# A change to a kernel

A Trainium2 kernel in raw Bass. Each change is traced through the code before it is run; then its result is given, and at the end why.

## The inputs

From the reference program:

~~~python
kernel_name = 'mk_conv_attn_hybrid_d2_conv_nchw768_r4_b6fe8a'
~~~

The reference program's inputs, by name, type and shape:

~~~text
x: float32 [4, 192, 16, 16]
L0_conv_w1: float32 [2, 8, 24, 24]
L0_conv_b1: float32 [2, 8, 24]
L0_conv_w2: float32 [2, 8, 24, 24]
L0_conv_b2: float32 [2, 8, 24]
L1_attn_w_qkv: float32 [192, 576]
L1_attn_b_qkv: float32 [576]
L1_attn_w_proj: float32 [192, 192]
L1_attn_b_proj: float32 [192]
L1_ffn_w_gate: float32 [192, 16]
L1_ffn_expert_bias: float32 [16]
L1_ffn_wg: float32 [16, 192, 384]
L1_ffn_wu: float32 [16, 192, 384]
L1_ffn_wd: float32 [16, 384, 192]
L1_ffn_swg: float32 [192, 384]
L1_ffn_swu: float32 [192, 384]
L1_ffn_swd: float32 [384, 192]
~~~

## The kernel

This version passes the check below. Parts that the changes do not touch are left out, as marked.

~~~python
from contextlib import ExitStack
import numpy as np
import concourse.bass as bass
from concourse import mybir
F32 = mybir.dt.float32
BF16 = mybir.dt.bfloat16
F16 = mybir.dt.float16
F32R = mybir.dt.float32r
I32 = mybir.dt.int32
U32 = mybir.dt.uint32
ALU = mybir.AluOpType
ACT = mybir.ActivationFunctionType
AX = mybir.AxisListType
B, C, H, W = 4, 192, 16, 16
N = H * W
TOK = B * N
NT = TOK // 128
CH = C // 2
WF = W // 2 + 1
MODES = H * WF
MA = 80
MB = MODES - MA
BLK = 24
GC = 2 * BLK
GROUPS = C // GC
IM = 64
LAMBDA = 0.01
HEADS, HD = 12, 16
HPT = HEADS // 2
SCALE = HD ** -0.5
E, TOPK, FF = 16, 2, 384
FC = FF // 128
TILE = 128
TILES = (TOK * TOPK + E * (TILE - 1)) // TILE
SLOTS = TILES * TILE
GU = 2 * 2 * FF
DN = FC * C
EXTRA = 11300
LATE = 14
EPS = 1e-5
HALVES = (range(0, NT // 2), range(NT // 2, NT))
NORM_PARTS = (range(0, NT - 2), range(NT - 2, NT))
WQ = 4 * 128 + C
BIAS_SET = 5
MEMBER_STEP = 5 + 2 * NT + 3
def constants():
# ... lines 47 to 59 left out
    f = np.concatenate([
        forward.reshape(2, 128, 2 * MODES).transpose(1, 0, 2).reshape(128, -1),
        np.eye(128),
        np.tile(np.arange(128), (128, 1)),
# ... lines 64 to 66 left out
        np.tile(128 * np.arange(32), (128, 1)),
    ], 1).astype(np.float32)
    before = (p[:, None] < p[None, :]) * 1.0
# ... lines 70 to 72 left out
F_FWD = 0
F_IDENT = F_FWD + 2 * 2 * MODES
F_IOTA = F_IDENT + 128
F_INV = F_IOTA + 128
F_TOKEN = F_INV + 3 * N
F_MASK = F_TOKEN + NT * TOPK
F_TILE0 = F_MASK + HPT
F_ALL = F_TILE0 + 32
def program(nc, a, out):
    ctx = ExitStack()
    with ctx:
        def sb(name, shape, dt=F32):
            return ctx.enter_context(nc.sbuf_tensor(name, shape, dt))
        def sem(name):
            return ctx.enter_context(nc.semaphore(name))
        xhat_rows = nc.dram_tensor("xhat_rows", [TOK, C], F32).ap()
        slot_rows = nc.dram_tensor("slot_rows", [SLOTS, C], F32).ap()
# ... lines 90 to 98 left out
        before, ones, upto = cb[:, 0:128], cb[:, 128:256], cb[0:E, 256:256 + E]
        down_all = sb("down_all", [128, E * DN])
        shared_gu = sb("shared_gu", [128, GU])
        shared_dn = sb("shared_dn", [128, DN])
        tok = sb("tok", [128, NT, C])
        tok_b = sb("tok_b", [128, NT, C])
        with nc.sbuf_tensor("rounded", [128, E * GU + EXTRA], F32R) as rounded:
            pass
        main = sb("main", [128, E * GU + EXTRA])
        at = [(E - LATE) * GU]
        def carve(cols, start=None):
            at[0] = (at[0] if start is None else start) + cols
            assert at[0] <= E * GU + EXTRA, at[0]
            return main[:, at[0] - cols:at[0]]
        def carve_r(cols):
            carve(cols)
            return rounded[:, at[0] - cols:at[0]]
# ... lines 116 to 126 left out
        spectral_end = at[0]
        wgate = sb("wgate", [128, 2, E])
        carve(0, E * GU)
        xT = [carve_r(B * 2 * N).rearrange("p (b k n) -> p b k n", b=B, k=2) for _ in range(2)]
# ... lines 131 to 155 left out
        bproj = carve(C)
        x2T = carve(B * 2 * N, E * GU).rearrange("p (b k n) -> p b k n", b=B, k=2)
        xhat2 = carve(NT * C).rearrange("p (t c) -> p t c", t=NT)
        assert at[0] <= after_xT
# ... lines 160 to 189 left out
        xgT = carve(2 * 256).rearrange("p (s k n) -> p s k n", s=2, k=2)
        silu = carve(2 * FF).rearrange("p (s f) -> p s f", s=2)
        assert at[0] <= after_xT
        hidden = carve(2 * FF, temporary).rearrange("p (s f) -> p s f", s=2)
        hiddenT = carve(FF)
        y_out = carve(2 * C).rearrange("p (s c) -> p s c", s=2)
        y_back = carve(NT * TOPK * C, 0).rearrange("p (t k c) -> p t k c", t=NT, k=TOPK)
# ... lines 197 to 199 left out
        bank = [ctx.enter_context(nc.psum_tensor(f"bank{i}", [128, 512], F32)) for i in range(8)]
        names = """ld_fwd ld_const ld_w1 ld_w2 ld_res ld_attn ld_qkv ld_shared ld_experts ld_late
        zeroed w_zeroed w_split bias_zeroed eps_set negated
        spec_done spec_act spec_dve hid_done hid_ready y_done y_clipped y_ready img_done img_ready
        tok_done tok_ready tok_b_ready stats_ready mv_ready std_ready rstd_ready xhat_ready
        xT_done xT_high xT_low qk_done v_done q_high q_low k_high k_low k_masked_pool k_masked_dve v_ready smax_done smax_ready rT_done qmax_ready
        st_done exp_ready pv_done recip_ready den_ready norm_ready proj_done attn_ready
        stats2 mv2 std2 rstd2 xhat2_ready xhat2_stored x2T_done x2T_ready
        logits_done exp_logit_ready route rank_done count_done base_done end_done inv_done
        padded_ready ended_ready onehot_ready expert_ready slot_token_ready
        sg_done su_done silu_s_ready hid_s_ready shared_done shared_ready
        xg_done xgT_ready gate_done up_done silu_ready hidden_ready hT_done hT_ready down_done y_out_ready
        mixed half_mixed outT_done outT_ready stored""".split()
        S = {n: sem(n) for n in names}
        ld_pix = [sem(f"ld_pix{b}") for b in range(B)]
        gathered = [sem(f"gathered{p}") for p in range(2)]
        y_stored = [sem(f"y_stored{p}") for p in range(2)]
        back = [sem(f"back{i}") for i in range(NT)]
        block = ctx.enter_context(nc.Block())
        def one_head_keys(engine, b, part, t):
            return engine.tensor_tensor(k_sb[part][:, b % 2, t], k_all[part][:, t, :].bitcast(F32).unsqueeze(1).broadcast_to([128, HPT, N]),
                                        mask.unsqueeze(2).broadcast_to([128, HPT, N]), ALU.mult)
        def shared_banks(u):
            return ((0, 2), (1, 3), (6, 7))[u % FC]
        def max_bank(n):
            return bank[2 + n % 3 if n < 12 else n % 2][:, :]
        def max_units(b, u):
            upto = lambda v: max(0, min(12, -(-12 * (v - 3) // 7)))
            return range(upto(u), upto(u + 1)) if b + 1 < B else range(0)
        def spectrum_units():
            for pair in range(2):
                for b in range(2 * pair, 2 * pair + 2):
                    yield bank[(3 * pair + b % 2) % 4][0:MA, 0:2 * C], y_low[0:MA, b].rearrange("p q r c -> p (q r c)")
                yield bank[(3 * pair + 2) % 4][:, 0:2 * C], y_high[:, 2 * pair:2 * pair + 2, :].rearrange("p b c -> p (b c)")
        def load_pixels(queue, b):
            queue.dma_start(pix[:, b, 0:2 * C].rearrange("p (k c) -> p k c", k=2),
                            a["x"][b].rearrange("c h w -> (c h w)").rearrange("(k p c) -> p k c", k=2, p=128)).then_inc(ld_pix[b], 16)
        def load_blocks(queue, dst, src, sem):
            for k in range(2):
                i, o = slice(BLK * k, BLK * k + BLK), slice(BLK * k, BLK * k + BLK)
                im = slice(IM + BLK * k, IM + BLK * k + BLK)
                block_k = src.rearrange("r (q k) i o -> k r i q o", k=2)[k]
                for r in range(2):
                    queue.dma_start(dst[i, :, r, o], block_k[r]).then_inc(sem, 16)
                    queue.dma_start(dst[im, :, 1 - r, o], block_k[r]).then_inc(sem, 16)
        @block.sync
        def _(sp):
            sp.dma_start(fwd, a["tables_f32"][:, F_FWD:F_IDENT].rearrange("p (k m) -> p k m", k=2)).then_inc(S["ld_fwd"], 16)
            for b in (1, 3):
                load_pixels(sp, b)
            sp.wait_ge(S["zeroed"], 3)
            load_blocks(sp, w2, a["w2"], S["ld_w2"])
            sp.dma_start(w2[GC:GC + 1, :, :, :], a["b2"].rearrange("r n o -> r (n o)").rearrange("r (q c) -> q r c", c=GC).unsqueeze(0)).then_inc(S["ld_w2"], 16)
            sp.dma_start(cf[:, F_IDENT:], a["tables_f32"][:, F_IDENT:]).then_inc(S["ld_const"], 16)
            sp.dma_start(cb[:, :], a["tables_bf16"]).then_inc(S["ld_attn"], 16)
            sp.dma_start(x_res, a["x"].rearrange("b c h w -> (b c h w)")
                         .rearrange("(q p f) -> p q f", q=2, p=128)).then_inc(S["ld_res"], 16)
            sp.wait_ge(S["w_zeroed"], 3)
            for m in range(2):
                for k in range(2):
                    sp.dma_start(wqkv_raw[0:CH, k, 256 * m:256 * m + 256].rearrange("p (t n) -> p t n", t=2)[:, :, 0:CH],
                                 a["w_qkv"][k * CH:(k + 1) * CH, m * C:(m + 1) * C].rearrange("p (t n) -> p t n", t=2)).then_inc(S["ld_qkv"], 16)
                sp.dma_start(wqkv_raw[CH:CH + 1, 1, 256 * m:256 * m + 256].rearrange("p (t n) -> p t n", t=2)[:, :, 0:CH],
                             a["b_qkv"][m * C:(m + 1) * C].rearrange("(t n) -> t n", t=2).unsqueeze(0)).then_inc(S["ld_qkv"], 16)
            sp.dma_start(wqkv_raw[0:CH, :, 512:WQ], a["w_qkv"][:, 2 * C:3 * C].rearrange("(k p) n -> p k n", k=2)).then_inc(S["ld_qkv"], 16)
            sp.dma_start(wqkv_raw[CH:CH + 1, 1, 512:WQ], a["b_qkv"][2 * C:3 * C].unsqueeze(0)).then_inc(S["ld_qkv"], 16)
            for r in range(4):
                sp.dma_start(wproj[32 * r:32 * r + HD, :, :],
                             a["w_proj"].rearrange("(j r d) n -> r d j n", r=4, d=HD)[r]).then_inc(S["ld_attn"], 16)
            sp.dma_start(bproj[:, :], a["b_proj"].partition_broadcast(128)).then_inc(S["ld_attn"], 16)
            sp.dma_start(wgate[0:CH, :, :], a["w_gate"].rearrange("(k p) n -> p k n", k=2)).then_inc(S["ld_attn"], 16)
            sp.dma_start(wgate[CH:CH + 1, 1, :], a["expert_bias"].unsqueeze(0)).then_inc(S["ld_attn"], 16)
            sg = shared_gu[0:CH, :].rearrange("p (k f) -> p k f", k=2)
            sp.dma_start(sg[:, :, 0:FF], a["swg"].rearrange("(k p) f -> p k f", k=2)).then_inc(S["ld_shared"], 16)
            sp.dma_start(sg[:, :, FF:], a["swu"].rearrange("(k p) f -> p k f", k=2)).then_inc(S["ld_shared"], 16)
            sp.dma_start(shared_dn[:, :].rearrange("p (k c) -> p k c", k=FC),
                         a["swd"].rearrange("(k p) c -> p k c", k=FC)).then_inc(S["ld_shared"], 16)
            for e in range(E - LATE):
                sp.dma_start(gu_e(e)[:, :, 0:FF], a["wg"][e].rearrange("(k p) f -> p k f", k=2)).then_inc(S["ld_experts"], 16)
                sp.dma_start(gu_e(e)[:, :, FF:], a["wu"][e].rearrange("(k p) f -> p k f", k=2)).then_inc(S["ld_experts"], 16)
            for e in range(E):
                sp.dma_start(dn_e(e), a["wd"][e].rearrange("(k p) c -> p k c", k=FC)).then_inc(S["ld_experts"], 16)
            sp.wait_ge(S["attn_ready"], B)
            sp.wait_ge(S["xhat2_ready"], NT)
            for e in range(E - LATE, E):
                sp.dma_start(gu_e(e)[:, :, 0:FF], a["wg"][e].rearrange("(k p) f -> p k f", k=2)).then_inc(S["ld_late"], 16)
                sp.dma_start(gu_e(e)[:, :, FF:], a["wu"][e].rearrange("(k p) f -> p k f", k=2)).then_inc(S["ld_late"], 16)
            def store(t, p):
                sp.wait_ge(S["y_out_ready"], t + 1)
                sp.dma_start(slot_rows[bass.ds(t * TILE, TILE), :], y_out[:, p, :]).then_inc(y_stored[p], 16)
            with sp.Fori(0, TILES // 2) as i:
                store(2 * i, 0)
                store(2 * i + 1, 1)
            store(TILES - 1, 0)
            for b in range(B):
                sp.wait_ge(S["outT_ready"], b + 1)
                sp.dma_start(out[b].rearrange("(k p) h w -> p k (h w)", k=2), out_T[0:CH, b]).then_inc(S["stored"], 16)
            sp.wait_ge(S["stored"], 16 * B)
        @block.gpsimd
        def _(pool):
            nc.gpsimd.memset(w1, 0.0).then_inc(S["zeroed"], 1)
            nc.gpsimd.memset(b1, 0.0).then_inc(S["zeroed"], 1)
            nc.gpsimd.memset(w2, 0.0).then_inc(S["zeroed"], 1)
            nc.gpsimd.memset(pix[:, :, 2 * C:], 0.0).then_inc(S["zeroed"], 1)
            pool.wait_ge(S["zeroed"], 4)
            nc.gpsimd.memset(b1[32:IM, :], 1.0).then_inc(S["zeroed"], 1)
            pool.wait_ge(S["zeroed"], 5)
            nc.gpsimd.memset(wqkv_raw, 0.0).then_inc(S["w_zeroed"], 1)
            nc.gpsimd.memset(wproj, 0.0).then_inc(S["w_zeroed"], 1)
            pool.wait_ge(S["w_zeroed"], 2)
            nc.gpsimd.memset(wqkv_raw[CH:CH + 1, 1, 256:512].rearrange("p (t n) -> p t n", t=2)[:, :, CH:CH + HPT], 1.0).then_inc(S["w_zeroed"], 1)
            pool.wait_ge(S["w_zeroed"], 3)
            for i, (part, value) in enumerate(((xT[0][CH:, :, :, :], 0.0), (xT[0][CH:CH + 1, :, 1, :], 1.0), (xT[1][CH:, :, :, :], 0.0),
                                               (v_sb, 1.0), (negmax, 0.0))):
                nc.gpsimd.memset(part.bitcast(F32), value).then_inc(S["bias_zeroed"], 1)
                pool.wait_ge(S["bias_zeroed"], i + 1)
            pool.wait_ge(S["tok_ready"], B)
            pool.wait_ge(S["ld_attn"], 8 * 16)
            nc.gpsimd.tensor_tensor(tok_b[:, :, :], tok[:, :, :],
                                    bproj[:, :].unsqueeze(1).broadcast_to([128, NT, C]), ALU.add).then_inc(S["tok_b_ready"], 1)
            for b in range(B):
                if b >= 2:
                    pool.wait_ge(S["st_done"], 12 * (b - 1))
                for part, t in ((0, 0), (1, 0), (1, 1)):
                    pool.wait_ge(S["k_high"] if part == 0 else S["k_low"], b + 1)
                    one_head_keys(nc.gpsimd, b, part, t).then_inc(S["k_masked_pool"], 1)
            pool.wait_ge(S["v_done"], B)
            pool.wait_ge(S["k_masked_pool"], 3 * B)
            nc.gpsimd.memset(x2T[CH:CH + 1, :, :, :], 1.0).then_inc(S["bias_zeroed"], 1)
            for t in range(NT):
                pool.wait_ge(S["xhat2_ready"], t + 1)
                pool.dma_start(xhat_rows[128 * t:128 * t + 128, :], xhat2[:, t, :]).then_inc(S["xhat2_stored"], 16)
            pool.wait_ge(S["xhat2_stored"], 16 * NT)
            pool.wait_ge(S["slot_token_ready"], 1)
            for t in range(TILES):
                if t >= 2:
                    pool.wait_ge(S["xg_done"], t - 1)
                pool.indirect_dma_start(xg[:, t % 2, :], None, xhat_rows,
                                        bass.IndirectOffsetOnAxis(ap=slot_token[:, t:t + 1], axis=0)).then_inc(gathered[t % 2], 16)
            pool.wait_ge(y_stored[0], 16 * ((TILES + 1) // 2))
            pool.wait_ge(y_stored[1], 16 * (TILES // 2))
            for t in range(NT):
                for k in range(TOPK):
                    j = t * TOPK + k
                    pool.indirect_dma_start(y_back[:, t, k, :], None, slot_rows,
                                            bass.IndirectOffsetOnAxis(ap=slot_i[:, j:j + 1].bitcast(U32), axis=0)).then_inc(back[t], 16)
        @block.scalar
        def _(act):
            for b in (0, 2):
                load_pixels(act, b)
            act.wait_ge(S["zeroed"], 5)
            load_blocks(act, w1, a["w1"], S["ld_w1"])
            with nc.allow_non_contiguous_dma(reason="a bias per channel"):
                for r in range(2):
                    act.dma_start(b1[IM * r:IM * r + GC, :], a["b1"][r].rearrange("n o -> (n o)").rearrange("(q p) -> p q", p=GC)).then_inc(S["ld_w1"], 16)
            for b in range(B):
                act.wait_ge(S["spec_done"], 2 * b + 1)
                act.activation(spec[:, 0:2, b * MODES:(b + 1) * MODES],
                               bank[2 * b % 4][:, 0:2 * MODES].rearrange("p (q m) -> p q m", q=2), ACT.Copy).then_inc(S["spec_act"], 1)
            act.wait_ge(S["ld_w1"], 10 * 16)
            for v in range(2 * GROUPS):
                bp, q = v // GROUPS, v % GROUPS
                act.wait_ge(S["hid_done"], v + 1)
                act.activation(hid[:, q, bp * 2 * MODES:(bp + 1) * 2 * MODES],
                               bank[4 + v % 4][:, 0:2 * MODES], ACT.Relu, bias=b1[:, q:q + 1]).then_inc(S["hid_ready"], 1)
            act.wait_ge(S["eps_set"], 1)
            act.activation(warm, eps_col, ACT.Sqrt)
            def token_major(s):
                pair, h = s // 2, s % 2
                act.wait_ge(S["tok_done"], s + 1)
                dst = tok[:, 4 * pair + h:4 * pair + h + 3:2, :].rearrange("p b (g i) -> p b g i", i=3)
                src = bank[s][:, 0:3 * 128].rearrange("p (i b g) -> p b g i", i=3, b=2)
                act.activation(dst, src, ACT.Copy).then_inc(S["tok_ready"], 1)
            def deviations(tiles, mv, std_sem):
                act.wait_ge(S[mv], tiles.stop)
                act.activation(std[:, tiles.start:tiles.stop], meanvar[:, tiles.start:tiles.stop, 1], ACT.Sqrt, bias=eps_col).then_inc(S[std_sem], 1)
            def xT_high(b):
                act.wait_ge(S["xT_done"], b + 1)
                act.activation(xT[0][0:CH, b, :, :], bank[4 + b][0:CH, :].rearrange("p (k n) -> p k n", k=2), ACT.Copy).then_inc(S["xT_high"], 1)
            def high_parts(b):
                act.wait_ge(S["qk_done"], b + 1)
                if b >= 1:
                    act.wait_ge(S["k_masked_pool"], 3 * b)
                    act.wait_ge(S["k_masked_dve"], b)
                act.activation(k_all[0], bank[1][:, :].rearrange("p (t n) -> p t n", t=2), ACT.Copy).then_inc(S["k_high"], 1)
                if b >= 2:
                    act.wait_ge(S["st_done"], 12 * (b - 1))
                act.activation(q_sb[0][:, b % 2], bank[0][:, :].rearrange("p (t n) -> p t n", t=2), ACT.Copy).then_inc(S["q_high"], 1)
            def values(b):
                if b == 0:
                    act.wait_ge(S["bias_zeroed"], BIAS_SET)
                act.wait_ge(S["v_done"], b + 1)
                if b >= 2:
                    act.wait_ge(S["pv_done"], 3 * (b - 1))
                act.activation(v_sb[:, b % 2, :, :, 0:HD],
                               bank[5][:, 0:2 * C].rearrange("p (k h d) -> p k h d", k=2, d=HD), ACT.Copy).then_inc(S["v_ready"], 1)
            def tokens_for_experts(b):
                act.wait_ge(S["x2T_done"], b + 1)
                act.activation(x2T[0:CH, b, :, :], bank[b % 2][0:CH, :].rearrange("p (k n) -> p k n", k=2), ACT.Copy).then_inc(S["x2T_ready"], 1)
            def shared_silu(u):
                act.wait_ge(S["sg_done"], u + 1)
                if u >= 2:
                    act.wait_ge(S["hid_s_ready"], u - 1)
                act.activation(silu_s[u % 2], bank[shared_banks(u)[0]][:, :], ACT.Silu).then_inc(S["silu_s_ready"], 1)
# ... lines 404 to 441 left out
            def columns(t, p):
                act.wait_ge(S["xg_done"], t + 1)
                if not (isinstance(t, int) and t < 2):
                    act.wait_ge(S["up_done"], t - 1)
                act.activation(xgT[0:CH, p, :, :], bank[5][0:CH, 0:256].rearrange("p (k n) -> p k n", k=2), ACT.Copy).then_inc(S["xgT_ready"], 1)
            def gate(t, p):
                act.wait_ge(S["gate_done"], t + 1)
                if not (isinstance(t, int) and t < 2):
                    act.wait_ge(S["hidden_ready"], t - 1)
                act.activation(silu[:, p, :], bank[p][:, 0:FF], ACT.Silu).then_inc(S["silu_ready"], 1)
            def hidden_columns(t):
                act.wait_ge(S["hT_done"], t + 1)
                if not (isinstance(t, int) and t < 1):
                    act.wait_ge(S["down_done"], t)
                act.activation(hiddenT, bank[4][:, 0:FF], ACT.Copy).then_inc(S["hT_ready"], 1)
            def step(t, p):
                if not (isinstance(t, int) and t + 1 >= TILES):
                    gate(t + 1, 1 - p)
                hidden_columns(t)
                if not (isinstance(t, int) and t + 2 >= TILES):
                    columns(t + 2, p)
# ... lines 463 to 478 left out
        def _(dve):
# ... lines 480 to 489 left out
            dve.wait_ge(S["ld_qkv"], 8 * 16)
            for cols, scale in ((slice(0, 256), SCALE), (slice(256, WQ), 1.0)):
                vec.tensor_scalar(wqkv[0][:, :, cols], wqkv_raw[:, :, cols], scale, None, ALU.mult).then_inc(S["w_split"], 1)
            dve.wait_ge(S["w_split"], 2)
            for cols, scale in ((slice(0, 256), SCALE), (slice(256, WQ), 1.0)):
                vec.scalar_tensor_tensor(wqkv[1][:, :, cols], wqkv_raw[:, :, cols], scale, wqkv[0][:, :, cols].bitcast(F32),
                                         ALU.mult, ALU.subtract).then_inc(S["w_split"], 1)
# ... lines 497 to 503 left out
            def add_input(z):
                pair, jj = z // 2, z % 2
                dve.wait_ge(S["img_done"], z + 1)
                vec.tensor_tensor(img[:, pair, 384 * jj:384 * jj + 384], bank[4 + z][:, 0:384],
                                  x_res[:, pair, 384 * jj:384 * jj + 384], ALU.add).then_inc(S["img_ready"], 1)
            def statistics(tiles, sem_stats, sem_mv, ready):
                for t in tiles:
                    ready(t)
                    vec.bn_stats(stats[:, t, :], tok[:, t, :]).then_inc(S[sem_stats], 1)
                for t in tiles:
                    dve.wait_ge(S[sem_stats], t + 1)
                    vec.bn_aggr(meanvar[:, t, :], stats[:, t, :]).then_inc(S[sem_mv], 1)
            def normal(tiles, dst, part, sem_std, sem_rstd, sem_out):
                dve.wait_ge(S[sem_std], part + 1)
                vec.reciprocal(rstd[:, tiles.start:tiles.stop], std[:, tiles.start:tiles.stop]).then_inc(S[sem_rstd], 1)
                dve.wait_ge(S[sem_rstd], part + 1)
                for t in tiles:
                    vec.tensor_scalar(dst[:, t, :], tok[:, t, :], meanvar[:, t, 0:1], rstd[:, t:t + 1],
                                      ALU.subtract, ALU.mult).then_inc(S[sem_out], 1)
            def xT_low(b):
                dve.wait_ge(S["xT_high"], b + 1)
                vec.tensor_tensor(xT[1][0:CH, b, :, :], bank[4 + b][0:CH, :].rearrange("p (k n) -> p k n", k=2),
                                  xT[0][0:CH, b, :, :].bitcast(F32), ALU.subtract).then_inc(S["xT_low"], 1)
            def low_parts(b):
                dve.wait_ge(S["k_high"], b + 1)
                if b >= 1:
                    dve.wait_ge(S["k_masked_pool"], 3 * b)
                vec.tensor_tensor(k_all[1], bank[1][:, :].rearrange("p (t n) -> p t n", t=2), k_all[0].bitcast(F32), ALU.subtract).then_inc(S["k_low"], 1)
                if b >= 2:
                    dve.wait_ge(S["st_done"], 12 * (b - 1))
                one_head_keys(vec, b, 0, 1).then_inc(S["k_masked_dve"], 1)
                dve.wait_ge(S["q_high"], b + 1)
                vec.tensor_tensor(q_sb[1][:, b % 2], bank[0][:, :].rearrange("p (t n) -> p t n", t=2), q_sb[0][:, b % 2].bitcast(F32),
                                  ALU.subtract).then_inc(S["q_low"], 1)
            def maxima(b, units):
                for u in units:
                    n, qh, g6 = 12 * b + u, u // 6, u % 6
                    if b >= 1 and u == 0:
                        dve.wait_ge(S["rT_done"], b)
                    dve.wait_ge(S["smax_done"], n + 1)
                    col = CH + 2 * g6 % HPT
                    vec.tensor_reduce(negmax[:, g6 // 3, qh, col:col + 2], max_bank(n).rearrange("p (h n) -> p h n", h=2),
                                      AX.X, ALU.max, negate=True).then_inc(S["smax_ready"], 1)
            def maxima_to_queries(b):
                dve.wait_ge(S["rT_done"], b + 1)
                dve.wait_ge(S["q_high"], b + 1)
                vec.tensor_copy(q_sb[0][CH:CH + HPT, b % 2], bank[5][CH:CH + HPT, :].rearrange("p (t n) -> p t n", t=2)).then_inc(S["qmax_ready"], 1)
            def normalise(quad):
                b, j, s = quad // 3, quad % 3, quad % 2
                dve.wait_ge(S["pv_done"], quad + 1)
                vec.reciprocal(recip[:, s], bank[6 + s][:, 0:N]).then_inc(S["recip_ready"], 1)
                dve.wait_ge(S["recip_ready"], quad + 1)
                vec.stream_shuffle(den[:, s], recip[:, s], [HD + i % HD for i in range(32)]).then_inc(S["den_ready"], 1)
                dve.wait_ge(S["den_ready"], quad + 1)
                if b >= 2 and j == 0:
                    dve.wait_ge(S["proj_done"], b - 1)
                vec.tensor_tensor(o_sb[:, b % 2, j], bank[6 + s][:, 0:N], den[:, s], ALU.mult).then_inc(S["norm_ready"], 1)
            def add_attention(b):
                dve.wait_ge(S["proj_done"], b + 1)
                if b == 0:
                    dve.wait_ge(S["tok_b_ready"], 1)
                vec.tensor_tensor(tok[:, 2 * b:2 * b + 2, :], tok_b[:, 2 * b:2 * b + 2, :],
                                  bank[5][:, 0:2 * C].rearrange("p (h c) -> p h c", h=2), ALU.add).then_inc(S["attn_ready"], 1)
            for z in range(3):
                add_input(z)
            for half in range(2):
                statistics(HALVES[half], "stats_ready", "mv_ready", lambda t: dve.wait_ge(S["tok_ready"], 2 * (t // 4) + t % 2 + 1))
                normal(HALVES[half], xhat, half, "std_ready", "rstd_ready", "xhat_ready")
                if half == 0:
                    add_input(3)
                    for b in range(2):
# ... lines 575 to 599 left out
            def shared_hidden(u):
                dve.wait_ge(S["silu_s_ready"], u + 1)
                dve.wait_ge(S["su_done"], u + 1)
                if u == FC:
                    dve.wait_ge(S["shared_done"], 2)
                vec.tensor_tensor(hid_s[:, u % FC, :], silu_s[u % 2], bank[shared_banks(u)[1]][:, :], ALU.mult).then_inc(S["hid_s_ready"], 1)
            def shared_rows(u):
                dve.wait_ge(S["shared_done"], u + 1)
                vec.tensor_tensor(tok_b[:, 2 * u:2 * u + 2, :], tok[:, 2 * u:2 * u + 2, :],
                                  bank[7 - u % 2][:, 0:2 * C].rearrange("p (h c) -> p h c", h=2), ALU.add).then_inc(S["shared_ready"], 1)
            steps = [0]
            def step(instruction):
                steps[0] += 1
                instruction.then_inc(S["route"], 1)
                dve.wait_ge(S["route"], steps[0])
            def per_tile(x, n=E):
                return x.unsqueeze(2).broadcast_to([128, NT, n])
            def put(instruction):
                steps[0] += 1
                instruction.then_inc(S["route"], 1)
# ... lines 620 to 668 left out
            def hidden_rows(t, p):
                dve.wait_ge(S["silu_ready"], t + 1)
                dve.wait_ge(S["up_done"], t + 1)
                if not (isinstance(t, int) and t < 2):
                    dve.wait_ge(S["hT_done"], t - 1)
                vec.tensor_tensor(hidden[:, p, :], silu[:, p, :], bank[2 + p][:, 0:FF], ALU.mult).then_inc(S["hidden_ready"], 1)
            def down_rows(t, p, half):
                dve.wait_ge(S["down_done"], t + 1)
                if not (isinstance(t, int) and t < 2):
                    dve.wait_ge(y_stored[p], 16 * half)
                vec.tensor_copy(y_out[:, p, :], bank[6][:, 0:C]).then_inc(S["y_out_ready"], 1)
            def expert_step(t, p, half):
                if not (isinstance(t, int) and t + 1 >= TILES):
                    hidden_rows(t + 1, 1 - p)
                down_rows(t, p, half)
            hidden_rows(0, 0)
            shared_rows(0)
# ... lines 686 to 692 left out
            def mix(t):
                dve.wait_ge(back[t], 16 * TOPK)
                vec.scalar_tensor_tensor(tok[:, t, :], y_back[:, t, 0, :], weight[:, t, 0:1], tok_b[:, t, :], ALU.mult, ALU.add).then_inc(S["half_mixed"], 1)
                dve.wait_ge(S["half_mixed"], t + 1)
                vec.scalar_tensor_tensor(tok_b[:, t, :], y_back[:, t, 1, :], weight[:, t, 1:2], tok[:, t, :], ALU.mult, ALU.add).then_inc(S["mixed"], 1)
# ... lines 698 to 709 left out
        def _(pe):
            mm, tr = nc.tensor.matmul, nc.tensor.transpose
            pe.wait_ge(S["ld_fwd"], 16)
            pe.wait_ge(S["zeroed"], 4)
            for u in range(2 * B):
# ... lines 715 to 719 left out
                for q in range(2):
                    for k in range(2):
                        col = k * C + (2 * (u % 2) + q) * GC
                        for r in range(2):
                            last = mm(bank[u % 4][IM * r:IM * r + IM, q * MODES:(q + 1) * MODES], pix[:, b, col:col + IM],
                                      fwd[:, k, r * MODES:(r + 1) * MODES], start=(k == 0), stop=(k == 1))
                last.then_inc(S["spec_done"], 1)
            pe.wait_ge(S["negated"], 1)
            for v in range(2 * GROUPS):
# ... lines 729 to 731 left out
                if v >= 4:
                    pe.wait_ge(S["hid_ready"], v - 3)
                mm(bank[4 + v % 4][:, 0:2 * MODES], w1[:, q, :, :], spec[:, q, bp * 2 * MODES:(bp + 1) * 2 * MODES],
                   start=True, stop=True).then_inc(S["hid_done"], 1)
            pe.wait_ge(S["negated"], 2)
            pe.wait_ge(S["spec_act"], B)
            pe.wait_ge(S["spec_dve"], B)
            for u, (dst, _) in enumerate(spectrum_units()):
                pair, k = u // 3, u % 3
                pe.wait_ge(S["hid_ready"], GROUPS * (pair + 1))
                if u >= 4:
                    pe.wait_ge(S["y_ready"], u - 3)
                for q in range(GROUPS):
                    if k < 2:
                        m = (2 * pair + k) * MODES
                        last = mm(dst[:, 2 * q * GC:2 * (q + 1) * GC], hid[:, q, m:m + MA], w2[:, q, :, :], start=True, stop=True)
                    else:
                        for bb in range(2):
                            m = (2 * pair + bb) * MODES + MA
                            for r in range(2):
                                last = mm(dst[IM * r:IM * r + MB, bb * C + q * GC:bb * C + (q + 1) * GC], hid[:, q, m:m + MB],
                                          w2[:, q, r, :], start=True, stop=True)
                last.then_inc(S["y_done"], 1)
            pe.wait_ge(S["ld_const"], 16)
            def inverse(z):
                pair, jj = z // 2, z % 2
                pe.wait_ge(S["y_ready"], 3 * (pair + 1))
                if z == 0:
                    pe.wait_ge(S["hid_ready"], 8)
                for j in range(2):
                    for k in range(3):
                        for bb in range(2):
                            b, rows = 2 * pair + bb, slice(0, 128 if k == 1 else MA)
                            y = y_high[:, b, :] if k == 1 else y_low[0:MA, b, :, k // 2, :]
                            last = mm(bank[4 + z][64 * bb:64 * bb + 64, j * C:(j + 1) * C], inv[rows, k, (2 * jj + j) * 64:(2 * jj + j) * 64 + 64],
                                      y, start=(k == 0), stop=(k == 2))
                last.then_inc(S["img_done"], 1)
            def token_major(s):
                pair, h = s // 2, s % 2
                pe.wait_ge(S["img_ready"], 2 * (pair + 1))
                if s == 0:
                    pe.wait_ge(S["y_ready"], 6)
                for i in range(3):
                    last = tr(bank[s][:, 128 * i:128 * i + 128], img[:, pair, 256 * i + 128 * h:256 * i + 128 * h + 128], ident)
                last.then_inc(S["tok_done"], 1)
            def xhat_T(b):
                if b == 2:
                    pe.wait_ge(S["img_ready"], 4)
                pe.wait_ge(S["xhat_ready"], 2 * b + 2)
                for k in range(2):
                    for h in range(2):
                        last = tr(bank[4 + b][0:CH, 256 * k + 128 * h:256 * k + 128 * h + 128], xhat[:, 2 * b + h, k * CH:(k + 1) * CH], ident)
                last.then_inc(S["xT_done"], 1)
            rows = (slice(0, CH), slice(0, CH + 1))
            def mm3(dst, w, x, first=True, last=True):
                mm(dst, w(0), x(0), start=first, stop=False)
                mm(dst, w(0), x(1), start=False, stop=False)
                return mm(dst, w(1), x(0), start=False, stop=last)
            def project_qk(b):
                pe.wait_ge(S["xT_low"], b + 1)
                if b == 0:
                    pe.wait_ge(S["tok_ready"], 4)
                    pe.wait_ge(S["bias_zeroed"], BIAS_SET)
                    pe.wait_ge(S["w_split"], 4)
                elif b == 1:
                    pe.wait_ge(S["q_low"], 1)
                else:
                    pe.wait_ge(S["smax_ready"], 12 * b)
                for m in (1, 0):
                    for t in range(2):
                        for k in range(2):
                            last = mm3(bank[m][:, t * N:(t + 1) * N], lambda i: wqkv[i][:, k, m * 256 + t * 128:m * 256 + t * 128 + 128],
                                       lambda i: xT[i][:, b, k, :], k == 0, k == 1)
                last.then_inc(S["qk_done"], 1)
            def project_v(b):
                if b == 0:
                    pe.wait_ge(S["xT_low"], 2)
                elif b == 1:
                    pe.wait_ge(S["v_ready"], 1)
                else:
                    pe.wait_ge(S["qmax_ready"], b)
                for h in range(2):
                    for k in range(2):
                        last = mm3(bank[5][:, h * C:(h + 1) * C], lambda i: xT[i][:, b, k, 128 * h:128 * h + 128],
                                   lambda i: wqkv[i][:, k, 512:WQ], k == 0, k == 1)
                last.then_inc(S["v_done"], 1)
            def scores_for_max(b, units):
                for u in units:
                    n, qh, g6 = 12 * b + u, u // 6, u % 6
                    if u == 0:
                        pe.wait_ge(S["q_high"], b + 1)
                        if b:
                            pe.wait_ge(S["q_low"], b + 1)
                        pe.wait_ge(S["k_masked_pool"], 3 * b + 1)
                    if u == 3:
                        pe.wait_ge(S["k_masked_dve"], b + 1)
                    if b or u >= 3:
                        pe.wait_ge(S["smax_ready"], n - (1 if b else 2))
                    t, h = g6 // 3, 2 * g6 % HPT
                    last = mm(max_bank(n), q_sb[0][:, b % 2, t, 128 * qh:128 * qh + 128],
                              k_sb[0][:, b % 2, t, h:h + 2, :], start=True, stop=True)
                    last.then_inc(S["smax_done"], 1)
            def maxima_rows(b):
                pe.wait_ge(S["smax_ready"], 12 * b + 12)
                if b == 0:
                    pe.wait_ge(S["v_ready"], 2)
                elif b == 1:
                    pe.wait_ge(S["qmax_ready"], 1)
                else:
                    pe.wait_ge(S["attn_ready"], b - 1)
                for t in range(2):
                    for qh in range(2):
                        last = tr(bank[5][0:CH + HPT, t * N + 128 * qh:t * N + 128 * qh + 128], negmax[:, t, qh, :], ident)
                last.then_inc(S["rT_done"], 1)
            def scores(b, u):
                n, kh, g6 = 12 * b + u, u // 2 % 2, 2 * (u // 4) + u % 2
                if u == 0:
                    pe.wait_ge(S["k_masked_pool"], 3 * b + 3)
                    pe.wait_ge(S["q_low"], b + 1)
                if n >= 3:
# ... lines 852 to 859 left out
            def attend(quad):
                b, j, s = quad // 3, quad % 3, quad % 2
                pe.wait_ge(S["exp_ready"], 4 * quad + 4)
                if quad >= 2:
                    pe.wait_ge(S["norm_ready"], quad - 1)
                for kh in range(2):
                    for h in range(4):
                        last = mm(bank[6 + s][32 * h:32 * h + 32, 0:N], v_sb[:, b % 2, kh, 4 * j + h, :], probs[:, s, kh, h, :],
                                  start=(kh == 0), stop=(kh == 1))
                last.then_inc(S["pv_done"], 1)
            def project_out(b):
                pe.wait_ge(S["norm_ready"], 3 * b + 3)
                if b + 2 < B:
                    pe.wait_ge(S["v_ready"], b + 3)
                else:
                    pe.wait_ge(S["qmax_ready"], B)
                if b == B - 1:
                    pe.wait_ge(S["attn_ready"], b)
                for h in range(2):
                    for j in range(3):
                        last = mm(bank[5][:, h * C:(h + 1) * C], o_sb[:, b % 2, j, 128 * h:128 * h + 128], wproj[:, j, :],
                                  start=(j == 0), stop=(j == 2))
                last.then_inc(S["proj_done"], 1)
            for z in range(3):
                inverse(z)
            for s in range(2):
                token_major(s)
            inverse(3)
            for b in range(2):
                xhat_T(b)
            for s in range(2, 4):
                token_major(s)
            project_qk(0)
            project_v(0)
            for b in range(2, B):
                xhat_T(b)
            scores_for_max(0, range(4))
            project_qk(1)
            scores_for_max(0, range(4, 8))
            project_v(1)
            scores_for_max(0, range(8, 12))
            for b in range(B):
                if b:
                    attend(3 * b - 1)
                maxima_rows(b)
                if 0 < b < B - 1:
                    project_qk(b + 1)
                    project_v(b + 1)
                pe.wait_ge(S["qmax_ready"], b + 1)
                for u in range(12):
                    if b and u == 2:
                        project_out(b - 1)
                    scores(b, u)
                    scores_for_max(b + 1, max_units(b, u))
                    if u in (7, 11):
                        attend(3 * b + u // 4 - 1)
            def shared_gate_up(u):
                half, f = u // FC, u % FC
                for m in range(2):
                    for b in range(2):
                        for k in range(2):
                            last = mm(bank[shared_banks(u)[m]][:, b * N:(b + 1) * N],
                                      shared_gu[0:CH, k * 2 * FF + m * FF + 128 * f:k * 2 * FF + m * FF + 128 * f + 128],
                                      x2T[0:CH, 2 * half + b, k, :], start=(k == 0), stop=(k == 1))
                    last.then_inc(S["su_done" if m else "sg_done"], 1)
            def shared_down(u):
                for h in range(2):
                    t = 2 * u + h
                    for f in range(FC):
                        last = mm(bank[7 - u % 2][:, h * C:(h + 1) * C], hid_s[:, f, 128 * (t % 4):128 * (t % 4) + 128],
                                  shared_dn[:, f * C:(f + 1) * C], start=(f == 0), stop=(f == FC - 1))
                last.then_inc(S["shared_done"], 1)
            def rank_and_count():
                pe.wait_ge(S["route"], MEMBER_STEP)
                rank = bank[5][:, 0:NT * E].rearrange("p (t e) -> p t e", t=NT)
                for t in range(NT):
                    last = mm(bank[4][0:E, 256:384], member[:, t, :], ones, start=(t == 0), stop=(t == NT - 1))
                last.then_inc(S["count_done"], 1)
                mm(rank, before, member, start=True, stop=False, skip_group_check=True)
                for t in range(NT - 1):
                    mm(rank[:, t + 1:, :], ones, member[:, t:t + 1, :].broadcast_to([128, NT - 1 - t, E]),
                       start=False, stop=False, skip_group_check=True)
            def base():
                pe.wait_ge(S["padded_ready"], 1)
                rank = bank[5][:, 0:NT * E].rearrange("p (t e) -> p t e", t=NT)
                mm(rank, padded[0:E, :], before[0:E, 0:E].unsqueeze(1).broadcast_to([E, NT, E]), start=False, stop=True,
                   skip_group_check=True).then_inc(S["base_done"], 1)
                mm(bank[4][0:E, 384:416], upto, padded[0:E, 0:32], start=True, stop=True).then_inc(S["end_done"], 1)
            def slot_tokens():
                pe.wait_ge(S["ended_ready"], 1)
                mm(bank[4][0:1, 448:480], ones[0:E, 0:1], ended[0:E, :], start=True, stop=True)
                pe.wait_ge(S["onehot_ready"], 1)
                for s in range(NT * TOPK):
                    last = mm(bank[5][:, 128:160], is_part[:, s, :], id_tile[:, s, :], start=(s == 0), stop=(s == NT * TOPK - 1))
                last.then_inc(S["inv_done"], 1)
            def tokens_for_experts(b):
                pe.wait_ge(S["xhat2_ready"], 2 * b + 2)
                if b >= 2:
                    pe.wait_ge(S["x2T_ready"], b - 1)
                for k in range(2):
                    for h in range(2):
                        last = tr(bank[b % 2][0:CH, 256 * k + 128 * h:256 * k + 128 * h + 128], xhat2[:, 2 * b + h, k * CH:(k + 1) * CH], ident)
                last.then_inc(S["x2T_done"], 1)
            def gate_logits(tiles):
                for t in tiles:
                    for k in range(2):
                        last = mm(bank[4][:, t * E:(t + 1) * E], x2T[rows[k], t // 2, k, 128 * (t % 2):128 * (t % 2) + 128],
                                  wgate[rows[k], k, :], start=(k == 0), stop=(k == 1))
                last.then_inc(S["logits_done"], 1)
            pe.wait_ge(S["ld_shared"], 3 * 16)
            pe.wait_ge(S["ld_attn"], 8 * 16)
            attend(3 * B - 1)
            for b in range(B - 1):
                tokens_for_experts(b)
            pe.wait_ge(S["exp_ready"], 48)
            pe.wait_ge(S["x2T_ready"], B - 1)
            shared_gate_up(0)
            project_out(B - 1)
            pe.wait_ge(S["bias_zeroed"], BIAS_SET + 1)
            gate_logits(NORM_PARTS[0])
            tokens_for_experts(B - 1)
            pe.wait_ge(S["x2T_ready"], B)
            gate_logits(NORM_PARTS[1])
            shared_gate_up(1)
            pe.wait_ge(S["attn_ready"], B)
            rank_and_count()
            pe.wait_ge(S["norm_ready"], 12)
            base()
            shared_gate_up(2)
            slot_tokens()
            pe.wait_ge(S["hid_s_ready"], FC)
            shared_down(0)
            pe.wait_ge(S["ld_experts"], 16 * (2 * (E - LATE) + E))
            pe.wait_ge(S["ld_late"], 16 * 2 * LATE)
            pe.wait_ge(S["expert_ready"], 1)
            pe.wait_ge(S["slot_token_ready"], 1)
            def tokens_T(t, p, half):
                pe.wait_ge(gathered[p], 16 * half + 16)
                if not (isinstance(t, int) and t < 1):
                    pe.wait_ge(S["xgT_ready"], t)
                for k in range(2):
                    last = tr(bank[5][0:CH, 128 * k:128 * k + 128], xg[:, p, k * CH:(k + 1) * CH], ident)
                last.then_inc(S["xg_done"], 1)
            def gate_up(t, p, m, e):
                if m == 0:
                    pe.wait_ge(S["xgT_ready"], t + 1)
                if not (isinstance(t, int) and t < 2):
                    pe.wait_ge(S["hidden_ready" if m else "silu_ready"], t - 1)
                for k in range(2):
                    last = mm(bank[2 * m + p][:, 0:FF], xgT[0:CH, p, k, :], main[0:CH, bass.ds(e * GU + k * 2 * FF + m * FF, FF)],
                              start=(k == 0), stop=(k == 1))
                last.then_inc(S["up_done" if m else "gate_done"], 1)
            def hidden_T(t, p):
                pe.wait_ge(S["hidden_ready"], t + 1)
                if not (isinstance(t, int) and t < 1):
                    pe.wait_ge(S["hT_ready"], t)
                for f in range(FC):
                    last = tr(bank[4][:, 128 * f:128 * f + 128], hidden[:, p, 128 * f:128 * f + 128], ident)
                last.then_inc(S["hT_done"], 1)
            def down(t, e):
                pe.wait_ge(S["hT_ready"], t + 1)
                if not (isinstance(t, int) and t < 1):
                    pe.wait_ge(S["y_out_ready"], t)
                for f in range(FC):
                    last = mm(bank[6][:, 0:C], hiddenT[:, 128 * f:128 * f + 128], down_all[:, bass.ds(e * DN + f * C, C)],
                              start=(f == 0), stop=(f == FC - 1))
                last.then_inc(S["down_done"], 1)
            def expert(t):
                return pe.value_load(expert_i[0:1, bass.ds(t, 1)], min_val=0, max_val=E - 1)
            def step(t, p, half):
                more = not (isinstance(t, int) and t + 1 >= TILES)
                if more:
                    e = expert(t + 1)
                    gate_up(t + 1, 1 - p, 0, e)
                hidden_T(t, p)
                if more:
                    gate_up(t + 1, 1 - p, 1, e)
                if not (isinstance(t, int) and t + 2 >= TILES):
                    tokens_T(t + 2, p, half + 1)
                down(t, expert(t))
            tokens_T(0, 0, 0)
# ... lines 1041 to 1067 left out
_NAMES = {"x": "x", "w1": "L0_conv_w1", "b1": "L0_conv_b1", "w2": "L0_conv_w2", "b2": "L0_conv_b2",
# ... lines 1069 to 1071 left out
def kernel(**inputs):
    import concourse.bacc as bacc
    from concourse.bass_utils import run_bass_kernel_spmd
    nc = bacc.Bacc("TRN2", target_bir_lowering=False, num_devices=1)
    tables = constants()
    arrays = {k: np.ascontiguousarray(inputs[v]) for k, v in _NAMES.items()}
    arrays.update(tables_f32=tables[0], tables_bf16=tables[1])
    aps = {k: nc.dram_tensor(k, v.shape, mybir.dt.from_np(v.dtype), kind="ExternalInput").ap() for k, v in arrays.items()}
    out = nc.dram_tensor("out", [B, C, H, W], F32, kind="ExternalOutput").ap()
    program(nc, aps, out)
    return run_bass_kernel_spmd(nc, [arrays], core_ids=[0]).results[0]["out"]
~~~

## The check

Each version is built for the chip and then run in the instruction-level simulator with its race detector on. The run must end, and the outputs must be finite and agree with the reference within bounds. A version can fail by a data race, a semaphore race, a deadlock, NaN or inf, wrong values, a read of memory that it has not written, or a refusal by the build. The simulator fills memory that was never written with NaN and refuses most reads of bytes that still belong to an earlier tile.

## Change 1, to the kernel above

~~~diff
--- before.py
+++ after.py
@@ -254,7 +254,7 @@
             sp.dma_start(cb[:, :], a["tables_bf16"]).then_inc(S["ld_attn"], 16)
             sp.dma_start(x_res, a["x"].rearrange("b c h w -> (b c h w)")
                          .rearrange("(q p f) -> p q f", q=2, p=128)).then_inc(S["ld_res"], 16)
-            sp.wait_ge(S["w_zeroed"], 3)
+            sp.wait_ge(S["w_zeroed"], 4)
             for m in range(2):
                 for k in range(2):
                     sp.dma_start(wqkv_raw[0:CH, k, 256 * m:256 * m + 256].rearrange("p (t n) -> p t n", t=2)[:, :, 0:CH],
@@ -306,9 +306,12 @@
             pool.wait_ge(S["zeroed"], 5)
             nc.gpsimd.memset(wqkv_raw, 0.0).then_inc(S["w_zeroed"], 1)
             nc.gpsimd.memset(wproj, 0.0).then_inc(S["w_zeroed"], 1)
-            pool.wait_ge(S["w_zeroed"], 2)
+            nc.gpsimd.memset(wgate[:, :, :], 0.0).then_inc(S["w_zeroed"], 1)
+            pool.wait_ge(S["w_zeroed"], 3)
             nc.gpsimd.memset(wqkv_raw[CH:CH + 1, 1, 256:512].rearrange("p (t n) -> p t n", t=2)[:, :, CH:CH + HPT], 1.0).then_inc(S["w_zeroed"], 1)
-            pool.wait_ge(S["w_zeroed"], 3)
+            pool.wait_ge(S["w_zeroed"], 4)
+            nc.gpsimd.memset(shared_gu[CH:, :], 0.0).then_inc(S["w_zeroed"], 1)
+            pool.wait_ge(S["w_zeroed"], 5)
             for i, (part, value) in enumerate(((xT[0][CH:, :, :, :], 0.0), (xT[0][CH:CH + 1, :, 1, :], 1.0), (xT[1][CH:, :, :, :], 0.0),
                                                (v_sb, 1.0), (negmax, 0.0))):
                 nc.gpsimd.memset(part.bitcast(F32), value).then_inc(S["bias_zeroed"], 1)
@@ -323,9 +326,6 @@
                 for part, t in ((0, 0), (1, 0), (1, 1)):
                     pool.wait_ge(S["k_high"] if part == 0 else S["k_low"], b + 1)
                     one_head_keys(nc.gpsimd, b, part, t).then_inc(S["k_masked_pool"], 1)
-            pool.wait_ge(S["v_done"], B)
-            pool.wait_ge(S["k_masked_pool"], 3 * B)
-            nc.gpsimd.memset(x2T[CH:CH + 1, :, :, :], 1.0).then_inc(S["bias_zeroed"], 1)
             for t in range(NT):
                 pool.wait_ge(S["xhat2_ready"], t + 1)
                 pool.dma_start(xhat_rows[128 * t:128 * t + 128, :], xhat2[:, t, :]).then_inc(S["xhat2_stored"], 16)
@@ -782,7 +782,6 @@
                     for h in range(2):
                         last = tr(bank[4 + b][0:CH, 256 * k + 128 * h:256 * k + 128 * h + 128], xhat[:, 2 * b + h, k * CH:(k + 1) * CH], ident)
                 last.then_inc(S["xT_done"], 1)
-            rows = (slice(0, CH), slice(0, CH + 1))
             def mm3(dst, w, x, first=True, last=True):
                 mm(dst, w(0), x(0), start=first, stop=False)
                 mm(dst, w(0), x(1), start=False, stop=False)
@@ -919,8 +918,8 @@
                     for b in range(2):
                         for k in range(2):
                             last = mm(bank[shared_banks(u)[m]][:, b * N:(b + 1) * N],
-                                      shared_gu[0:CH, k * 2 * FF + m * FF + 128 * f:k * 2 * FF + m * FF + 128 * f + 128],
-                                      x2T[0:CH, 2 * half + b, k, :], start=(k == 0), stop=(k == 1))
+                                      shared_gu[:, k * 2 * FF + m * FF + 128 * f:k * 2 * FF + m * FF + 128 * f + 128],
+                                      x2T[:, 2 * half + b, k, :], start=(k == 0), stop=(k == 1))
                     last.then_inc(S["su_done" if m else "sg_done"], 1)
             def shared_down(u):
                 for h in range(2):
@@ -963,9 +962,10 @@
             def gate_logits(tiles):
                 for t in tiles:
                     for k in range(2):
-                        last = mm(bank[4][:, t * E:(t + 1) * E], x2T[rows[k], t // 2, k, 128 * (t % 2):128 * (t % 2) + 128],
-                                  wgate[rows[k], k, :], start=(k == 0), stop=(k == 1))
+                        last = mm(bank[4][:, t * E:(t + 1) * E], x2T[:, t // 2, k, 128 * (t % 2):128 * (t % 2) + 128],
+                                  wgate[:, k, :], start=(k == 0), stop=(k == 1))
                 last.then_inc(S["logits_done"], 1)
+            pe.wait_ge(S["w_zeroed"], 5)
             pe.wait_ge(S["ld_shared"], 3 * 16)
             pe.wait_ge(S["ld_attn"], 8 * 16)
             attend(3 * B - 1)
@@ -975,7 +975,6 @@
             pe.wait_ge(S["x2T_ready"], B - 1)
             shared_gate_up(0)
             project_out(B - 1)
-            pe.wait_ge(S["bias_zeroed"], BIAS_SET + 1)
             gate_logits(NORM_PARTS[0])
             tokens_for_experts(B - 1)
             pe.wait_ge(S["x2T_ready"], B)
~~~

### Trace

1. The hunks, in order.
- Hunk 1 (SP): the wait before the `wqkv_raw` loads goes from `w_zeroed` 3 to 4.
- Hunk 2 (Pool): adds `memset(wgate[:, :, :], 0.0)` and `memset(shared_gu[CH:, :], 0.0)`, each +1 on `w_zeroed`; Pool's own waits become 3, 4, 5.
- Hunk 3 (Pool): removes the waits `v_done >= B` and `k_masked_pool >= 3 * B`, and the memset of `x2T[CH:CH + 1]` to 1.0 with its sixth `bias_zeroed` increment.
- Hunk 4 (PE): removes `rows`.
- Hunk 5 (PE): `shared_gate_up` reads `shared_gu` and `x2T` on 128 partitions instead of 0:96.
- Hunk 6 (PE): `gate_logits` reads `x2T` and `wgate` on 128 partitions; adds `pe.wait_ge(S["w_zeroed"], 5)`.
- Hunk 7 (PE): removes `pe.wait_ge(S["bias_zeroed"], BIAS_SET + 1)`.

2. Can a `w_zeroed` wait be met by the wrong increments? Pool increments for `wqkv_raw` (1), `wproj` (2), `wgate` (3), then waits for 3; the ones patch of `wqkv_raw` (4), waits for 4; `shared_gu` (5), waits for 5. Value 4 therefore means the first four memsets are complete, since the fifth is issued only after Pool has seen 4. SP's wait for 4 and PE's wait for 5 each have one meaning, and 5 is the final total, so both are reached.

3. Is the new `wgate` memset ordered against its loads? `sp.dma_start(wgate[0:CH, :, :], ...)` and `sp.dma_start(wgate[CH:CH + 1, 1, :], a["expert_bias"]...)` are issued after `sp.wait_ge(S["w_zeroed"], 4)`, which covers increment 3. PE reads after `ld_attn >= 8 * 16`: `cb`, four `wproj` loads, `bproj` and two `wgate` loads make 8. Final contents: rows 0:96 weights, row 96 zero for k = 0 and `expert_bias` for k = 1, rows 97:128 zero.

4. `shared_gu[CH:, :]` is partitions 96:128, starting on a quadrant boundary, an SBUF operand, legal for GpSimd. SP's loads write `shared_gu[0:CH, :]`, disjoint partitions, so they need no order against the memset. PE's first read in `shared_gate_up(0)` follows `w_zeroed >= 5` and `ld_shared >= 3 * 16`. Its neighbours on Pool are separated from it by the waits for 4 and 5.

5. Who writes `x2T[96:128]` before PE reads it? Under the name `x2T` the printed writer is `act.activation(x2T[0:CH, b, :, :], ...)`, rows 0:96 only. `x2T = carve(B * 2 * N, E * GU)` is `main[:, E*GU : E*GU + 2048]`, with E·GU = 16 × 1536 = 24576. After `carve(0, E * GU)`, `xT[0]` is `rounded[:, 24576:26624]`, the same columns and the same `"p (b k n) -> p b k n"` layout. `rounded` is released at its `pass` and `main` of the same size is allocated next, so the design is one address range under two tensor names; the `carve_r` bookkeeping relies on that. Pool writes `xT[0][CH:, :, :, :]` to 0.0 and then `xT[0][CH:CH + 1, :, 1, :]` to 1.0. So rows 97:128 hold zeros, and row 96 holds 0 for k = 0 and 1 for k = 1.

6. Do the values come out the same if those bytes are read? In `gate_logits`, t = 0, k = 0: row 96 gives 0 × 0; k = 1: 1.0 × `expert_bias`; rows 97:128 give 0 × 0. The same holds for t = 7 (b = 3). The old code added the bias through `rows[1]` at k = 1 only, so the sums agree. In `shared_gate_up` rows 96:128 of `shared_gu` are zero and the `x2T` side is 0 or 1, all finite. Both operands have K = 128 from partition 0, float32, legal for PE. Arithmetic on the raw bytes is unchanged.

7. Are the old writes ordered before the new reads? PE waits `bias_zeroed >= BIAS_SET` (5) in `project_qk(0)`, far ahead of `shared_gate_up(0)`. The printed ACT and DVE writers of `xT[0]` touch rows 0:96 only. Whether another carve in lines 131 to 197 overlaps these columns cannot be told from the printed lines.

8. Do those bytes belong to the name PE now reads? The last write to partitions 96:128 of columns 24576:26624 is through `xT[0]`, a view of `rounded`; `.bitcast(F32)` changes the dtype, not the tensor. The new matmuls read through `x2T`, a view of `main`. No printed instruction writes these partitions of these columns through `main`: the expert loads `gu_e(e)` lie below E·GU by the `bass.ds(e * GU + ...)` index, and `y_back` starts at column 0 with 3072 columns. Before the change, every `x2T` byte read was written through `main`: rows 0:96 by ACT, row 96 by the memset that hunk 3 removes. That memset rewrote a 1.0 already present at k = 1, which fits a need to write the row under the name `main`. The printed cross-reads such as `xT[0][0:CH, b, :, :].bitcast(F32)` stay within `rounded`. The simulator refuses most reads of bytes that still belong to an earlier tile, and `rounded` is the earlier tensor here. The first matmul of `shared_gate_up(0)` (m = 0, b = 0, k = 0) reads `x2T[:, 0, 0, :]`, columns 24576:24832, and its partitions 96:128 were last written as `rounded`. This occurs on every schedule.

9. The waits that leave with hunk 3. `v_done >= 4` and `k_masked_pool >= 12` guarded only the memset against PE's reads of `xT[0]`. The Pool DMAs that follow have their own `xhat2_ready >= t + 1`. ACT's overwrite of `x2T[0:CH, b]` waits `x2T_done`, raised by a PE transpose issued after all `project_qk` and `project_v` matmuls; the Trainium skill, page "PSUM — Partial Sum Buffer", states that matmuls start and complete in program order, so those reads are finished.

10. `bias_zeroed` now ends at 5. The printed waits ask for `BIAS_SET` = 5 or `i + 1` ≤ 5; the only printed wait for 6 is removed by hunk 7. `rows` was used in `gate_logits` alone after its definition among the printed lines; `scores` is partly left out (lines 852 to 859). The `rows` inside `inverse` is a local name.

11. Weighing. The semaphore counts close (steps 2, 10), the `wgate` and `shared_gu` memsets are ordered (steps 3, 4), and the arithmetic would match (step 6). What remains is step 8: partitions 96:128 of `x2T` are read through `main` while last written through `rounded`, with the only `main` write of row 96 deleted. A pass needs the simulator to treat the two names as plain shared bytes; the Trainium skill does not say. The forecast is a refused read of another tensor's data at the first matmul of `shared_gate_up(0)`.

Verdict before the run: it reads memory that it has not written, or goes out of bounds (chance of passing: 27 in 100).

### Result

The version read memory that it had not written, or went out of bounds.

~~~text
RuntimeError: Attempt to read data for sbuf tensor main (id: 14) accessed memory that's potentially conflicting with
  - rounded (line 105, 
~~~

## Trying a fix

Step 8 found it: `main` (id: 14) is the tensor read through `x2T`, and line 105 in the cut message belongs to `rounded`, last writer of partitions 96:128. The repair must write `x2T[CH:]` through `main` after the `xT[0]` reads and before `shared_gate_up(0)`.

~~~diff
--- before.py
+++ after.py
@@ -327,4 +327,7 @@
                     pool.wait_ge(S["k_high"] if part == 0 else S["k_low"], b + 1)
                     one_head_keys(nc.gpsimd, b, part, t).then_inc(S["k_masked_pool"], 1)
+            pool.wait_ge(S["v_done"], B)
+            pool.wait_ge(S["k_masked_pool"], 3 * B)
+            nc.gpsimd.memset(x2T[CH:, :, :, :], 1.0).then_inc(S["bias_zeroed"], 1)
             for t in range(NT):
                 pool.wait_ge(S["xhat2_ready"], t + 1)
@@ -974,4 +977,5 @@
             pe.wait_ge(S["exp_ready"], 48)
             pe.wait_ge(S["x2T_ready"], B - 1)
+            pe.wait_ge(S["bias_zeroed"], BIAS_SET + 1)
             shared_gate_up(0)
             project_out(B - 1)
~~~

All 32 padding partitions are now written through `main`. `v_done >= 4` puts that after the last `xT[0]` reads, and PE waits for `bias_zeroed` 6 before its first full read. The ones meet zero weights except at row 96, k = 1, where they add `expert_bias`. Pool's waits depend only on PE work issued earlier, so no cycle appears. The remaining risk is a left-out line that uses partitions 96:128 of these columns, which looks unlikely. Chance of passing: 90 in 100.

The patched version passed the check.

The run confirms that the refusal is gone and the counts close; the patched version was not run on a chip. It cures the fault for the check by writing the bytes again under `main`, keeping the 128-partition reads; by the printed code that write changes no result on a chip. "The repair must write `x2T[CH:]`" is too strong: going back to the narrower reads, with the memset of row 96 restored, is the original kernel's way, which passed. It gives up the removal of hunk 3's memset and waits, and PE now waits before `shared_gate_up(0)`. "Pool's waits depend only on PE work" is false: Pool itself raises `k_masked_pool`. That wait was not tested alone; `v_done >= 4` already puts the memset after all of PE's reads of `xT[0]`.

## Why change 1 failed

The rule that decides comes from the message: in most reads, bytes last written through one tensor are refused when read through another laid over the same addresses. The message names no instruction; the first matmul of `shared_gate_up(0)` is likely. Before the change, the reads stopped at `0:CH` or row 96, and ACT and the deleted memset wrote both through `main`. By the printed code a chip would likely read the same leftover zeros and ones.

On a chip. Only the checker objects to this; by the printed code and the pages no harm to the result on a chip follows (not run).

The trace in hindsight. The forecast was right, and step 8 decided it. Step 7 slips in naming DVE writers of `xT[0]`, since the printed DVE code writes `xT[1][0:CH, b, :, :]` and reads `xT[0]`. The failing run settles step 11's doubt, that the two names are not treated as plain shared bytes, and bears out step 5's inference that `main` takes addresses of `rounded`. Step 9 says that `k_masked_pool >= 12` guarded the memset against PE's reads of `xT[0]`; Pool's own key products raise that semaphore, and `v_done >= 4` alone covers those reads. Step 7 left the left-out carves open; the patched version passes the check with them, though the run shows none of their columns. Step 10's claim about `rows` rested partly on the left-out part of `scores`. That the refused read is the first matmul of `shared_gate_up(0)` stays likely, not confirmed.

To carry over. When a change widens a read or drops a write in a region aliased by two tensors (`main` and `rounded`), check that every byte read was last written under the name now read; in most reads the simulator refuses even correct leftover values written under the other name.
